# A change to a kernel

A Trainium2 kernel in raw Bass. Each change is traced through the code before it is run; then its result is given, and at the end why.

## The inputs

From the reference program:

~~~python
kernel_name = 'mk_adj_ffn_d4_adj_r2_8b2232'
~~~

The reference program's inputs, by name, type and shape:

~~~text
x: float32 [64, 128, 128]
adj: float32 [64, 128, 128]
L0_gnn_W_rel: float32 [128, 128]
L0_gnn_b_rel: float32 [128]
L0_gnn_W_root: float32 [128, 128]
L0_gnn_ln_gamma: float32 [128]
L0_gnn_ln_beta: float32 [128]
L0_ffn_U_i: float32 [128, 128]
L0_ffn_V_i: float32 [128, 128]
L0_ffn_b_i: float32 [128]
L0_ffn_U_f: float32 [128, 128]
L0_ffn_V_f: float32 [128, 128]
L0_ffn_b_f: float32 [128]
L0_ffn_U_c: float32 [128, 128]
L0_ffn_V_c: float32 [128, 128]
L0_ffn_b_c: float32 [128]
L0_ffn_U_o: float32 [128, 128]
L0_ffn_V_o: float32 [128, 128]
L0_ffn_b_o: float32 [128]
L1_gnn_weight: float32 [256, 128]
L1_gnn_bias: float32 [128]
L1_ffn_Wr: float32 [128, 8]
L1_ffn_br: float32 [8]
L1_ffn_W1: float32 [8, 128, 256]
L1_ffn_b1: float32 [8, 256]
L1_ffn_W2: float32 [8, 256, 128]
L1_ffn_b2: float32 [8, 128]
L1_ffn_gamma: float32 [128]
L1_ffn_beta: float32 [128]
L2_gnn_Wq: float32 [128, 128]
L2_gnn_Wk: float32 [128, 128]
L2_gnn_Wv: float32 [128, 128]
L2_gnn_Wo: float32 [128, 128]
L2_gnn_bo: float32 [128]
L2_ffn_Wr: float32 [128, 8]
L2_ffn_W1s: float32 [128, 512]
L2_ffn_b1s: float32 [512]
L2_ffn_W2s: float32 [512, 128]
L2_ffn_b2s: float32 [128]
L2_ffn_W1p: float32 [8, 128, 512]
L2_ffn_b1p: float32 [8, 512]
L2_ffn_W2p: float32 [8, 512, 128]
L2_ffn_b2p: float32 [8, 128]
L3_gnn_weight: float32 [128, 128]
L3_gnn_bias: float32 [128]
L3_ffn_router_w: float32 [32, 128]
L3_ffn_router_b: float32 [32]
L3_ffn_W1: float32 [32, 128, 32]
L3_ffn_b1: float32 [32, 32]
L3_ffn_W2: float32 [32, 32, 128]
L3_ffn_b2: float32 [32, 128]
~~~

## The kernel

This version passes the check below. Parts that the changes do not touch are left out, as marked.

~~~python
import concourse.bass as bass
from concourse import mybir
from contextlib import ExitStack
FP32 = mybir.dt.float32
INT32 = mybir.dt.int32
UINT32 = mybir.dt.uint32
ALU = mybir.AluOpType
ACT = mybir.ActivationFunctionType
AX = mybir.AxisListType
P = 128
B, T, H = 64, 128, 128
G = 4
NG = B // G
GW = G * T
# ... lines 15 to 24 left out
E2, F2 = 8, 512
# ... lines 26 to 32 left out
def pipelined(eng, n, parts):
    depth = max(lag for lag, _ in parts)
    first = depth + 2 + depth % 2
# ... lines 36 to 47 left out
def in_turn(n, parts):
    depth = max(lag for lag, _ in parts)
    for j in range(n + depth):
        for lag, emit in parts:
            if 0 <= j - lag < n:
                emit(j - lag)
def unrolled(n, parts):
    in_turn(n, [(lag, lambda i, emit=emit: emit(i, i % 2, i // 2)) for lag, emit in parts])
def reused(eng, sem, i, lag, per=1):
    if isinstance(i, int) and i < lag:
        return
    eng.wait_ge(sem, (i - (lag - 1)) * per)
def program(nc, a, out):
    ctx = ExitStack()
    with ctx:
        def sb(name, shape, dt=FP32):
            return ctx.enter_context(nc.sbuf_tensor(name, shape, dt))
# ... lines 65 to 68 left out
        def lb(name, shape, dt=FP32):
            return layers[0].enter_context(nc.sbuf_tensor(name, shape, dt))
# ... lines 71 to 80 left out
        X = sb("X", [P, B * H])
        AT = sb("AT", [P, B * T])
        FEAT = sb("FEAT", [P, B * T])
        AUX = sb("AUX", [P, B * T + B])
        EXP = sb("EXP", [P, 6144])
        BANKS = ctx.enter_context(nc.psum_tensor("BANKS", [P, 8, 512], FP32))
        PS = [BANKS[:, k, :] for k in range(8)]
        ident = sb("ident", [P, P])
# ... lines 89 to 108 left out
        def cols(t, i, w=GW, at=0, n=None):
            n = w if n is None else n
            return t[:, i * w + at:i * w + at + n] if isinstance(i, int) else t[:, bass.ds(i * w + at, n)]
# ... lines 112 to 120 left out
        setup = type("Signals", (), {n: ctx.enter_context(nc.semaphore("setup_" + n)) for n in ("zero", "const", "load")})
# ... lines 122 to 149 left out
        with nc.Block() as block:
            @block.gpsimd
            def _(pool):
                pool.memset(ident[:], 0.0).then_inc(s.zero, 1)
# ... lines 154 to 169 left out
        s = sems("l0", "in0 in1 adjT_ps adjT raw mv var rstd t1 t2 t3 t3b t4 r2 xn x1 h_ps hT hw_ps hw conv relu back x2 "
# ... lines 171 to 175 left out
        with nc.Block() as block:
            @block.sync
            def _(sp):
                def load(i, par, half):
# ... lines 180 to 182 left out
                    sp.dma_start(cols(X, i).rearrange("p (b j) -> p b j", b=G), dgroup(x_v, i)).then_inc(sin, 16)
                pipelined(sp, NG, [(0, load)])
            @block.vector
            def _(v):
# ... lines 187 to 189 left out
                def norm(i, par, half):
# ... lines 191 to 195 left out
                    v.tensor_tensor(cols(X, i), cols(X, i), WC[:, par], ALU.add).then_inc(s.x1, 1)
                def add(i, par, half):
                    v.wait_ge(s.back, i + 1)
                    v.wait_ge(s.x1, i + 1)
                    v.tensor_tensor(cols(X, i), cols(X, i), PS[4], ALU.add).then_inc(s.x2, 1)
# ... lines 201 to 225 left out
            def _(pe):
# ... lines 227 to 240 left out
                def conv(i, par, half):
# ... lines 242 to 248 left out
                    last.then_inc(s.conv, 1)
# ... lines 250 to 253 left out
                def xT(i, par, half):
                    pe.wait_ge(s.xn2, i + 1)
                    reused(pe, s.xT, i, 1)
                    transpose4(pe, PS[5], WE[:, par], s.x_ps)
# ... lines 258 to 261 left out
            def _(act):
                def adjT(i, par, half):
                    act.wait_ge(s.adjT_ps, i + 1)
                    act.copy(cols(AT, i), PS[0]).then_inc(s.adjT, 1)
                def hT(i, par, half):
                    act.wait_ge(s.h_ps, i + 1)
                    reused(act, s.conv, i, 2)
                    act.activation(WB[:, par], PS[1], ACT.Identity, scale=W["g0"][:], bias=W["be0"][:]).then_inc(s.hT, 1)
                def hw(i, par, half):
                    act.wait_ge(s.hw_ps, i + 1)
                    act.copy(WC2[:, par], PS[2]).then_inc(s.hw, 1)
                def relu(i, par, half):
                    act.wait_ge(s.conv, i + 1)
                    reused(act, s.back, i, 2)
                    act.activation(WD[:, par], PS[3], ACT.Relu, bias=W["b0"][:]).then_inc(s.relu, 1)
                def xT(i, par, half):
                    act.wait_ge(s.x_ps, i + 1)
                    dst = FEAT_v[:, G * i:G * i + G, :] if isinstance(i, int) else FEAT_v[:, bass.ds(i * G, G), :]
                    act.copy(dst, PS[5].rearrange("p (b t) -> p b t", b=G)).then_inc(s.xT, 1)
# ... lines 281 to 371 left out
        s = sems("l1", "w in0 in1 sum inv inv2 adjn adjT_ps adjT h h_ps x1 raw mv var rstd xn x_ps xT xw_ps xw conv relu back x2 "
# ... lines 373 to 379 left out
        with nc.Block() as block:
            @block.sync
            def _(sp):
# ... lines 383 to 385 left out
                def load(i, par, half):
# ... lines 387 to 402 left out
            def _(v):
                def rows(i, par, half):
                    v.wait_ge((s.in0, s.in1)[par], 16 * half + 16)
                    v.reduce_sum(ROWS[:, par, 0, :], STAGE[:, par].rearrange("p (b j) -> p b j", b=G), AX.X).then_inc(s.sum, 1)
# ... lines 407 to 415 left out
                def add(i, par, half):
                    v.wait_ge(s.h_ps, i + 1)
                    v.tensor_tensor(cols(X, i), cols(X, i), PS[0], ALU.add).then_inc(s.x1, 1)
# ... lines 419 to 424 left out
                def add2(i, par, half):
                    v.wait_ge(s.back, i + 1)
                    v.tensor_tensor(cols(X, i), cols(X, i), PS[5], ALU.add).then_inc(s.x2, 1)
# ... lines 428 to 435 left out
            def _(pe):
# ... lines 437 to 444 left out
                def xT(i, par, half):
                    pe.wait_ge(s.xn, i + 1)
                    reused(pe, s.xT, i, 1)
                    transpose4(pe, PS[2], WA[:, par], s.x_ps)
# ... lines 449 to 454 left out
                def conv(i, par, half):
# ... lines 456 to 462 left out
                    last.then_inc(s.conv, 1)
# ... lines 464 to 467 left out
                def feat(i, par, half):
# ... lines 469 to 474 left out
            def _(act):
                def adjT(i, par, half):
                    act.wait_ge(s.adjT_ps, i + 1)
                    reused(act, s.conv, i, 2)
                    act.copy(WC2[:, par], PS[1]).then_inc(s.adjT, 1)
                def xT(i, par, half):
                    act.wait_ge(s.x_ps, i + 1)
                    reused(act, s.conv, i, 2)
                    act.copy(WB[:, par], PS[2]).then_inc(s.xT, 1)
                def xw(i, par, half):
                    act.wait_ge(s.xw_ps, i + 1)
                    reused(act, s.conv, i, 2)
                    act.copy(WC[:, par], PS[3]).then_inc(s.xw, 1)
                def relu(i, par, half):
                    act.wait_ge(s.conv, i + 1)
                    reused(act, s.back, i, 2)
                    act.activation(WD[:, par], PS[4], ACT.Relu, bias=b1g[:]).then_inc(s.relu, 1)
                def feat(i, par, half):
                    act.wait_ge(s.y_ps, i + 1)
# ... lines 494 to 496 left out
                    last.then_inc(s.feat, 1)
                act.wait_ge(s.w, 3 * 16)
                pipelined(act, NG, [(3, relu), (2, xT), (2, adjT), (2, xw), (4, feat)])
        s = sems("route", "w br lg m nm e sm rs rw ld l1 l2 scl sc m2 nm2 e2 sm2 rs2 rw2 top idx d ed den w1 w2 idf "
# ... lines 501 to 522 left out
        with nc.Block() as block:
# ... lines 524 to 537 left out
            def _(pe):
# ... lines 539 to 543 left out
                pe.transpose(PS[2][0:E1, 0:B], R[:, 14, :], ident[0:B, 0:B]).then_inc(s.wdT, 1)
# ... lines 545 to 562 left out
            def _(v):
# ... lines 564 to 567 left out
                v.tensor_reduce(c1[:, 0:1], R[:, 0, :], AX.X, ALU.max, negate=True).then_inc(s.nm, 1)
# ... lines 569 to 581 left out
                v.tensor_reduce(c1[:, 2:3], R[:, 6, :], AX.X, ALU.max, negate=True).then_inc(s.nm2, 1)
# ... lines 583 to 596 left out
                v.reciprocal(R[:, 13, 0:1], R[:, 11, 2:3]).then_inc(s.w1, 1)
                v.wait_ge(s.w1, 1)
# ... lines 599 to 606 left out
                for k in range(2):
                    v.tensor_scalar(DIAG[:, 0, :, k], ident[0:B, 0:B], R[:, 13, k:k + 1], None, ALU.mult).then_inc(s.diag, 1)
# ... lines 609 to 623 left out
        s = sems("ex1", "w0 w1 w2 w3 h_ps gelu y_ps fb bet m1 z raw mv var rstd n x1")
# ... lines 625 to 630 left out
        with nc.Block() as block:
            @block.sync
            def _(sp):
                def load(i):
# ... lines 635 to 641 left out
            def _(pool):
# ... lines 643 to 646 left out
                def beta(i):
                    if i % G == 0:
                        x = cols(X, i // G).rearrange("p (b h) -> p b h", b=G)
                        pool.tensor_tensor(x, x, bet[:].unsqueeze(1).to_broadcast([P, G, H]), ALU.add).then_inc(s.bet, 1)
# ... lines 651 to 659 left out
            def _(pe):
                def up(i):
# ... lines 662 to 667 left out
                    last.then_inc(s.h_ps, 1)
                def down(i):
# ... lines 670 to 673 left out
                    pe.wait_ge(s.gelu, i + 1)
# ... lines 675 to 679 left out
                    last.then_inc(s.y_ps, 1)
# ... lines 681 to 683 left out
            def _(act):
                def gelu(i):
                    act.wait_ge(s.h_ps, i + 1)
# ... lines 687 to 691 left out
                    last.then_inc(s.gelu, 1)
                def first(i):
                    act.wait_ge(s.y_ps, i + 1)
                    reused(act, s.z, i, 2)
                    act.activation(M1[:, i % 2, 0:H], tile(PS[2 + i % 2], 0), ACT.Copy, scale=WBC[:, 2 * i:2 * i + 1]).then_inc(s.m1, 1)
# ... lines 697 to 729 left out
        with nc.Block() as block:
# ... lines 731 to 744 left out
            def _(pool):
# ... lines 746 to 750 left out
                def keep(i, par, half):
                    pool.wait_ge(s.xT, i + 1)
                    pool.tensor_copy(cols(FEAT, i), WB[:, par]).then_inc(s.keep, 1)
                    pool.wait_ge(s.xn, i + 1)
                    x = cols(X, i).rearrange("p (b h) -> p b h", b=G)
                    pool.tensor_tensor(x, x, bo_b[:].unsqueeze(1).to_broadcast([P, G, H]), ALU.add).then_inc(s.x1, 1)
                pool.wait_ge(s.w, 12 * 16)
                pipelined(pool, NG, [(0, dev), (2, keep)])
            @block.vector
            def _(v):
# ... lines 761 to 768 left out
                pipelined(v, NG, [(1, norm), (0, stats)])
            @block.tensor
            def _(pe):
                def xT(i, par, half):
                    pe.wait_ge(s.xn, i + 1)
                    reused(pe, s.xT, i, 1)
                    transpose4(pe, PS[0], WA[:, par], s.x_ps)
# ... lines 776 to 782 left out
                pipelined(pe, NG, [(2, values), (1, xT)])
            @block.scalar
            def _(act):
                def xT(i, par, half):
                    act.wait_ge(s.x_ps, i + 1)
                    reused(act, s.keep, i, 2)
                    reused(act, s.v_ps, i, 2)
                    act.copy(WB[:, par], PS[0]).then_inc(s.xT, 1)
                def values(i, par, half):
                    act.wait_ge(s.v_ps, i + 1)
                    act.copy(cols(VAL, i), PS[1]).then_inc(s.v, 1)
                pipelined(act, NG, [(2, values), (1, xT)])
# ... lines 795 to 802 left out
        with nc.Block() as block:
            @block.gpsimd
            def _(pool):
                pool.memset(VP, 0.0).then_inc(s.zero, 1)
                pool.wait_ge(s.zero, 1)
                def vp(i, par, half):
                    reused(pool, s.pv, i, 2)
                    pool.tensor_copy(VP[:, par, :, 0:HD], cols(VAL, i, H).rearrange("p (h d) -> p h d", h=HEADS)
# ... lines 811 to 813 left out
            def _(pe):
                def qk(i, par, half):
                    reused(pe, s.qk, i, 1)
                    for at, wt in enumerate((WqP, WkP)):
                        for c in range(NC):
                            last = pe.matmul(tile(PS[6], at * NC + c), wt[:, c * HC:(c + 1) * HC, :].rearrange("p h d -> p (h d)"),
                                             cols(FEAT, i, T), start=True, stop=True)
# ... lines 821 to 831 left out
                def transpose(i, par, half):
                    for k in range(2):
# ... lines 834 to 838 left out
                        for n in range(4):
                            last = pe.transpose(tile(PS[4 + k], n), tile(EXS[:, par], 4 * k + n), ident[:])
# ... lines 841 to 865 left out
            def _(act):
                def qk(i, par, half):
                    act.wait_ge(s.qk_ps, i + 1)
                    reused(act, s.score, i, 2, 2)
                    act.copy(QKS[:, par], PS[6]).then_inc(s.qk, 1)
# ... lines 871 to 881 left out
            def _(v):
                def tops(i, par, half):
                    reused(v, s.ex, i, 2, 2)
                    for k in range(2):
                        v.wait_ge(s.score, 2 * i + k + 1)
                        v.tensor_reduce(NEGMAX[:, par, 4 * k:4 * k + 4].rearrange("p (j c) -> p j c", j=2),
                                        BANKS[:, 2 * k:2 * k + 2, 0:NC * T].rearrange("p j (c t) -> p j c t", c=NC),
                                        AX.X, ALU.max, negate=True).then_inc(s.top, 1)
                def weigh(i, par, half):
                    reused(v, s.pv, i, 2)
                    for k in range(2):
                        v.wait_ge(s.pT, 2 * i + k + 1)
                        adj = cols(AT, i, T).unsqueeze(1).to_broadcast([P, 4, T])
# ... lines 895 to 903 left out
                def add(i, par, half):
                    v.wait_ge(s.y, i + 1)
                    v.tensor_tensor(cols(X, i, H), cols(X, i, H), PS[4][:, 0:H], ALU.add).then_inc(s.x1, 1)
                pipelined(v, B, [(1, tops), (2, weigh), (2, divide), (3, add)])
        layer()
        s = sems("rt2", "w blank ctab raw mv var rstd xn x_ps xT lg_ps lg top idx idf d th w2 oh m ms car rk rb pp pf pos ids twin sent "
                        "sent0 sent1 sent2 sent3 sent4 sent5 sent6 h_ps gelu y add")
# ... lines 911 to 916 left out
        OH = lb("OH", [P, NG, G, 2, E2])
        PFA = lb("PFA", [P, NG, G, 2])
# ... lines 919 to 926 left out
        B1P = lb("B1P", [E2, F2])
        B2BC = lb("B2BC", [P, E2, H])
        B2SH = lb("B2SH", [P, H])
        ROW2 = H + 1
        R_SEND = 7
# ... lines 932 to 937 stand in the diff
        HSH = EXP[:, 0:2 * C2 * GW].rearrange("p (a n) -> p a n", a=2)
        CAP2 = B * T + P
        NONE2 = lb("NONE2", [P, H + 2 * E2])
        ROWS2 = E2 * CAP2 + E2 * P
        sent2 = nc.dram_tensor("scratch_sent2", (ROWS2, ROW2), FP32, kind="Internal").ap()
        NT2 = 2 * B * T // P + E2
        made2 = nc.dram_tensor("scratch_made2", (2 * B * T + 2 * E2 * P, H), FP32, kind="Internal").ap()
        load_sh = ctx.enter_context(nc.semaphore("load_sh"))
        load_e2 = ctx.enter_context(nc.semaphore("load_e2"))
        with nc.Block() as block:
            @block.sync
            def _(sp):
                sp.dma_start(wr2[:], a["L2_ffn_Wr"]).then_inc(s.w, 16)
# ... lines 951 to 956 stand in the diff
                             a["L2_ffn_b2p"].rearrange("e d -> (e d)").partition_broadcast(P)).then_inc(load_e2, 16)
                sp.dma_start(B2SH[:], a["L2_ffn_b2s"].partition_broadcast(P)).then_inc(load_e2, 16)
                sp.wait_ge(s.ctab, 4)
                for k in range(E2):
                    sp.dma_start(sent2[E2 * CAP2 + k * P:E2 * CAP2 + (k + 1) * P, :], NONE2[:, E2 + k:E2 + k + ROW2]).then_inc(s.blank, 16)
                sp.wait_ge(s.blank, 1 + E2 * 16)
            @block.gpsimd
            def _(pool):
# ... lines 965 to 974 left out
                def send(i):
                    pool.wait_ge(s.pos, i + 1)
                    pool.wait_ge(s.twin, i + 1)
                    for k in range(G):
                        b = G * i + k
                        for n in range(2):
                            pool.indirect_dma_start(out=sent2, out_offset=bass.IndirectOffsetOnAxis(ap=POS[:, n, b:b + 1], axis=0),
                                                    in_=OUTBOX[:, i % R_SEND, n, k, :], in_offset=None).then_inc(s_sent[i % R_SEND], 16)
                in_turn(NG, [(0, dev), (6, send)])
                for r in range(R_SEND):
                    pool.wait_ge(s_sent[r], 2 * G * 16 * len(range(r, NG, R_SEND)))
            @block.tensor
            def _(pe):
                def xT(i):
                    pe.wait_ge(s.xn, i + 1)
                    reused(pe, s.xT, i, 1)
                    for k in range(G):
                        last = pe.transpose(tile(PS[0], k), OUTBOX[:, i % R_SEND, 0, k, 0:H], ident[:])
                    last.then_inc(s.x_ps, 1)
                def logits(i):
# ... lines 995 to 999 left out
                def up(i):
                    if i == 0:
                        pe.wait_ge(load_sh, 3 * 16)
                    for c in range(C2):
                        u = i * C2 + c
                        reused(pe, s.gelu, u, 2)
                        pe.matmul(PS[2 + c % 2], W1_sh[:, c * P:(c + 1) * P], WB[:, i % 2], start=True, stop=True
                                  ).then_inc(s.h_ps, 1)
                def down(i):
                    pe.wait_ge(s.gelu, (i + 1) * C2)
# ... lines 1010 to 1015 left out
                def rank(i):
# ... lines 1017 to 1022 left out
                    for k in range(G - 1):
                        rest = MR[:, i % 4, k, :].unsqueeze(1).to_broadcast([P, G - 1 - k, E2])
                        pe.matmul(PS[6][:, (k + 1) * E2:G * E2].rearrange("p (g e) -> p g e", e=E2), ones[:], rest,
                                  start=False, stop=False, skip_group_check=True)
                    before = CAR[:, i % 4, :].unsqueeze(1).to_broadcast([P, G, E2])
# ... lines 1028 to 1031 left out
                in_turn(NG, [(1, xT), (2, logits), (2, up), (5, rank), (3, down)])
            @block.scalar
            def _(act):
                def xT(i):
                    act.wait_ge(s.x_ps, i + 1)
                    reused(act, s.h_ps, i, 2, C2)
                    reused(act, s.lg_ps, i, 2)
                    act.copy(WB[:, i % 2], PS[0]).then_inc(s.xT, 1)
                def twin(i):
                    act.wait_ge(s.xn, i + 1)
                    act.copy(OUTBOX[:, i % R_SEND, 1, :, 0:H], OUTBOX[:, i % R_SEND, 0, :, 0:H]).then_inc(s.twin, 1)
                def gelu(i):
# ... lines 1044 to 1046 left out
                    for c in range(C2):
                        act.wait_ge(s.h_ps, i * C2 + c + 1)
                        act.activation(HSH[:, i % 2, c * GW:(c + 1) * GW], PS[2 + c % 2], ACT.Gelu,
                                       bias=b1_2[:, c:c + 1]).then_inc(s.gelu, 1)
# ... lines 1051 to 1053 left out
                in_turn(NG, [(1, xT), (3, th), (2, gelu), (2, twin)])
            @block.vector
            def _(v):
                def stats(i):
                    statistics(v, i, i % 2, STATS, MV, s.raw, s.mv)
                def norm(i):
# ... lines 1060 to 1064 left out
                    for k in range(G):
                        last = v.tensor_scalar(OUTBOX[:, slot, 0, k, 0:H], cols(X, G * i + k, H), MV[:, par, k, 0:1],
# ... lines 1067 to 1082 left out
                def choice(i):
# ... lines 1084 to 1090 left out
                    v.tensor_tensor(OH[:, i], iota8[:].unsqueeze(1).unsqueeze(1).to_broadcast([P, G, 2, E2]),
                                    IDXG[:, par].unsqueeze(3).to_broadcast([P, G, 2, E2]), ALU.is_equal).then_inc(s.oh, 1)
# ... lines 1093 to 1096 left out
                    v.reduce_sum(MS[:], MR[:, ring].rearrange("p g e -> p e g"), AX.X).then_inc(s.ms, 1)
                    v.wait_ge(s.ms, i + 1)
                    v.tensor_tensor(CAR[:, (i + 1) % 4, :], CAR[:, ring, :], MS[:], ALU.add).then_inc(s.car, 1)
                def place(i):
# ... lines 1101 to 1104 left out
                    v.tensor_tensor(PP[:], OH[:, i], RB[:].unsqueeze(2).to_broadcast([P, G, 2, E2]), ALU.mult).then_inc(s.pp, 1)
                    v.wait_ge(s.pp, i + 1)
                    v.reduce_sum(PFA[:, i], PP[:], AX.X).then_inc(s.pf, 1)
                    v.wait_ge(s.pf, i + 1)
                    v.tensor_copy(POS[:, :, G * i:G * i + G].rearrange("p n g -> p g n"), PFA[:, i]).then_inc(s.pos, 1)
                def add(i):
                    v.wait_ge(s.y, i + 1)
                    v.tensor_tensor(cols(X, i), cols(X, i), PS[4 + i % 2], ALU.add).then_inc(s.add, 1)
# ... lines 1113 to 1123 stand in the diff
        XTI = FEAT[:, 1100:1100 + 3 * P].rearrange("p (a n) -> p a n", a=3)
        YO = FEAT[:, 1500:1500 + R_OUT * H].rearrange("p (a n) -> p a n", a=R_OUT)
        HR = FEAT[:, 4096:4096 + R_H * F2].rearrange("p (a n) -> p a n", a=R_H)
        W1R = FEAT[:, 6144:6144 + R_W * F2].rearrange("p (a n) -> p a n", a=R_W)
        GE = room(0, NT2 * E2).rearrange("p (t e) -> p t e", e=E2)
        PRP = room(1200, NT2 * E2).rearrange("p (t e) -> p t e", e=E2)
        TT = room(2400, NT2)
        PREV, TOE, DD, ROWF, ONEH = (room(2600 + 200 * k, NT2) for k in range(5))
        BT = room(4096, C2 * NT2).rearrange("p (c t) -> p c t", c=C2)
# ... lines 1133 to 1140 left out
        EOF = lb("EOF", [P, NT2])
        EOFI = lb("EOFI", [P, NT2], INT32)
        ROWI = lb("ROWI", [P, NT2], INT32)
        with nc.Block() as block:
            @block.gpsimd
            def _(pool):
                pool.iota(TT, [[1, NT2]], base=0, channel_multiplier=0, allow_small_or_imprecise_dtypes=True)
# ... lines 1148 to 1152 left out
                def send(t):
                    pool.wait_ge(s.y, t + 1)
                    pool.indirect_dma_start(out=made2, out_offset=bass.IndirectOffsetOnAxis(ap=XI_I[:, t % R_IN, H:ROW2], axis=0),
                                            in_=YO[:, t % R_OUT, :], in_offset=None).then_inc(s_out[t % R_OUT], 16)
                in_turn(NT2, [(0, send)])
                for k in range(R_OUT):
                    pool.wait_ge(s_out[k], 16 * (NT2 // R_OUT))
            @block.sync
            def _(sp):
                def load(t):
                    r = sp.value_load(ROWI[0:1, t:t + 1]).with_bounds(min_val=0, max_val=ROWS2 - P)
# ... lines 1164 to 1181 stand in the diff
                pe.wait_ge(s.oneh, 1)
                for c in range(C2):
                    last = pe.matmul(PS[6 + c // 2][:, (c % 2) * 256:(c % 2) * 256 + NT2], B1P[:, c * P:(c + 1) * P], ONEH[0:E2, :],
                                     start=True, stop=True)
                last.then_inc(s.bb, 1)
                def turn(t):
                    pe.wait_ge(s_in[t % R_IN], 16 * (t // R_IN + 1))
                    reused(pe, s.xT, t, 2)
# ... lines 1190 to 1196 stand in the diff
                                         XTI[:, t % 3, :], start=True, stop=True)
                    last.then_inc(s.h_ps, 1)
                def down(t):
                    e = pe.value_load(EOFI[0:1, t:t + 1]).with_bounds(min_val=0, max_val=E2 - 1)
                    pe.wait_ge(s.gelu, t + 1)
                    reused(pe, s.y, t, 2)
                    for c in range(C2):
                        last = pe.matmul(PS[4 + t % 2][:, 0:H], tile(HR[:, t % R_H], c),
# ... lines 1205 to 1211 stand in the diff
            def _(act):
                def gelu(t):
                    act.wait_ge(s.h_ps, t + 1)
                    reused(act, s.y_ps, t, R_H)
                    for c in range(C2):
# ... lines 1217 to 1224 stand in the diff
                v.tensor_tensor(ZROW[:], PS[7][:, 0:E2], EBASE[:, 0, :], ALU.add).then_inc(s.zr, 1)
                v.tensor_scalar(AI[:], PS[7][:, 0:E2], float(P - 1), None, ALU.add).then_inc(s.ai, 1)
                v.wait_ge(s.ai, 1)
                v.tensor_scalar(BI[:], AI[:], 7, None, ALU.arith_shift_right).then_inc(s.bi, 1)
# ... lines 1229 to 1232 left out
                v.tensor_tensor(CUP[:], TRI[:], NTF[:].unsqueeze(1).to_broadcast([P, E2, E2]), ALU.mult).then_inc(s.cu, 1)
                v.wait_ge(s.cu, 1)
                v.reduce_sum(CUM[:], CUP[:], AX.X).then_inc(s.cu, 1)
                v.wait_ge(s.cu, 2)
                v.tensor_tensor(GE, TT.unsqueeze(2).to_broadcast([P, NT2, E2]), CUM[:].unsqueeze(1).to_broadcast([P, NT2, E2]),
                                ALU.is_ge).then_inc(s.ge, 1)
                v.wait_ge(s.ge, 1)
                v.reduce_sum(TOE, GE, AX.X).then_inc(s.sel, 1)
                v.tensor_tensor(PRP, GE, NTF[:].unsqueeze(1).to_broadcast([P, NT2, E2]), ALU.mult).then_inc(s.prp, 1)
                v.wait_ge(s.prp, 1)
                v.reduce_sum(PREV, PRP, AX.X).then_inc(s.prv, 1)
# ... lines 1244 to 1249 left out
                v.tensor_copy(EOFI[:], EOF[:]).then_inc(s.ex, 1)
                v.wait_ge(s.dd, 1)
                v.tensor_scalar(DD, DD, float(P), None, ALU.mult).then_inc(s.dd, 1)
                v.wait_ge(s.dd, 2)
                v.scalar_tensor_tensor(ROWF, TOE, float(CAP2), DD, ALU.mult, ALU.add).then_inc(s.row, 1)
# ... lines 1255 to 1269 stand in the diff
                    if t >= R_OUT:
                        v.wait_ge(s_out[t % R_OUT], 16 * (t // R_OUT))
# ... lines 1272 to 1278 stand in the diff
                       "shift1 sent0 sent1 sent2 sent3 sent4 sent5 sent6")
        s_got = (s.got0, s.got1, s.got2)
        GOT = EXP[:, 0:3 * 2 * GW].rearrange("p (a n k) -> p a n k", a=3, n=2)
        dw = lb("dw", [H, H])
# ... lines 1283 to 1314 left out
        with nc.Block() as block:
            @block.sync
            def _(sp):
# ... lines 1318 to 1337 left out
                in_turn(NG, [(0, fetch), (2, later)])
                sp.wait_ge(s.blank, 1 + E3 * 16)
            @block.gpsimd
            def _(pool):
# ... lines 1342 to 1357 left out
                def send(i):
                    pool.wait_ge(s.pos, i + 1)
                    pool.wait_ge(s.twin, i + 1)
                    for k in range(G):
                        b = G * i + k
                        pool.indirect_dma_start(out=sent3, out_offset=bass.IndirectOffsetOnAxis(ap=POS3[:, b:b + 1], axis=0),
                                                in_=OUTBOX3[:, i % R_SEND3, k, :], in_offset=None).then_inc(s_sent3[i % R_SEND3], 16)
                in_turn(NG, [(0, dev), (2, dev2), (6, send)])
                for r in range(R_SEND3):
# ... lines 1367 to 1372 stand in the diff
                    transpose4(pe, PS[0], WA[:, i % 2], s.x_ps)
                def support(i):
                    pe.wait_ge(s.xT, i + 1)
                    reused(pe, s.sw, i, 1)
                    for k in range(G):
                        last = pe.matmul(tile(PS[1], k), tile(WB[:, i % 2], k), dw[:], start=True, stop=True)
                    last.then_inc(s.sw_ps, 1)
                def conv(i):
                    bank = PS[2 + i % 2]
                    reused(pe, s.x1, i, 2)
                    pe.matmul(bank.rearrange("p (g h) -> p g h", g=G), ones[0:1, :], b3row[:].unsqueeze(1).to_broadcast([1, G, H]),
                              start=True, stop=False, skip_group_check=True)
                    pe.wait_ge(s.sw, i + 1)
                    for k in range(G):
                        last = pe.matmul(tile(bank, k), cols(AT, i, GW, k * T, T), tile(WC2[:, i % 2], k),
                                         start=False, stop=(k == G - 1), skip_group_check=True)
                    last.then_inc(s.conv, 1)
                def feat(i):
                    pe.wait_ge(s.xn2, i + 1)
                    reused(pe, s.f, i, 1)
                    for k in range(G):
                        last = pe.transpose(tile(PS[4], k), tile(WE[:, i % 2], k), ident[:])
                    last.then_inc(s.f_ps, 1)
                def logits(i):
                    pe.wait_ge(s.f, i + 1)
                    reused(pe, s.idx, i, 1)
                    pe.matmul(PS[5][:, 0:G * E3].rearrange("p (g e) -> p g e", g=G), ones[0:1, :],
                              rbrow[:].unsqueeze(1).to_broadcast([1, G, E3]), start=True, stop=False, skip_group_check=True)
# ... lines 1401 to 1404 left out
                def rank(i):
# ... lines 1406 to 1411 left out
                    for k in range(G - 1):
                        rest = HOT[:, i % 4, k, :].unsqueeze(1).to_broadcast([P, G - 1 - k, E3])
                        pe.matmul(PS[6][:, (k + 1) * E3:G * E3].rearrange("p (g e) -> p g e", e=E3), ones[:], rest,
                                  start=False, stop=False, skip_group_check=True)
                    before = CAR3[:, i % 4, :].unsqueeze(1).to_broadcast([P, G, E3])
                    pe.matmul(dst.rearrange("p (g e) -> p g e", e=E3), ones[:], before,
                              start=False, stop=True, skip_group_check=True).then_inc(s.rk, 1)
# ... lines 1419 to 1425 stand in the diff
                    act.wait_ge(s.shift1, i + 1)
                    reused(act, s.x_ps, i, 2)
                    for k in range(G):
                        last = act.activation(tile(WA[:, i % 2], k), cols(X, G * i + k, H), ACT.Identity,
                                              scale=RS[:, i % 2, 1, k:k + 1], bias=NB3[:, i % 2, k:k + 1])
                    last.then_inc(s.xn, 1)
                def xT(i):
                    act.wait_ge(s.x_ps, i + 1)
                    reused(act, s.sw_ps, i, 2)
                    act.copy(WB[:, i % 2], PS[0]).then_inc(s.xT, 1)
                def support(i):
                    act.wait_ge(s.sw_ps, i + 1)
                    reused(act, s.conv, i, 2)
                    act.copy(WC2[:, i % 2], PS[1]).then_inc(s.sw, 1)
                def norm2(i):
# ... lines 1441 to 1443 left out
                    for k in range(G):
                        last = act.activation(tile(WE[:, par], k), cols(X, G * i + k, H), ACT.Identity,
                                              scale=OUTBOX3[:, slot, k, H:H + 1], bias=OUTBOX3[:, slot, k, H + 1:H + 2])
                    last.then_inc(s.xn2, 1)
                    act.copy(OUTBOX3[:, slot, :, 0:H], cols(X, i).rearrange("p (k h) -> p k h", k=G)).then_inc(s.twin, 1)
                def feat(i):
                    act.wait_ge(s.f_ps, i + 1)
                    reused(act, s.lg_ps, i, 2)
                    act.copy(WF[:, i % 2], PS[4]).then_inc(s.f, 1)
                in_turn(NG, [(1, norm), (1, xT), (1, support), (3, norm2), (3, feat)])
            @block.vector
            def _(v):
                def combine(i):
                    v.wait_ge(s_got[i % 3], 2 * 16 * (i // 3 + 1))
                    for n in range(2):
                        for k in range(G):
                            b = G * i + k
                            x = cols(X, b, H)
# ... lines 1462 to 1472 left out
                def add(i):
                    v.wait_ge(s.conv, i + 1)
                    v.scalar_tensor_tensor(cols(X, i), PS[2 + i % 2], 0.0, cols(X, i), ALU.max, ALU.add).then_inc(s.x1, 1)
# ... lines 1476 to 1496 left out
                def choice(i):
# ... lines 1498 to 1500 left out
                    v.tensor_tensor(HOT[:, ring], iota32[:].unsqueeze(1).to_broadcast([P, G, E3]),
                                    IDX3[:, par, :, 0].unsqueeze(2).to_broadcast([P, G, E3]), ALU.is_equal).then_inc(s.hot, 1)
                    v.wait_ge(s.hot, i + 1)
                    v.reduce_sum(MS3[:], HOT[:, ring].rearrange("p g e -> p e g"), AX.X).then_inc(s.ms, 1)
                    v.wait_ge(s.ms, i + 1)
                    v.tensor_tensor(CAR3[:, (i + 1) % 4, :], CAR3[:, ring, :], MS3[:], ALU.add).then_inc(s.car, 1)
                def place(i):
# ... lines 1508 to 1513 left out
                    v.reduce_sum(PF3[:, i % 2, :], PP3[:], AX.X).then_inc(s.pf, 1)
# ... lines 1515 to 1526 left out
                in_turn(NG, [(1, shift1), (3, shift), (0, combine), (0, stats), (6, place), (5, choice), (2, add), (4, top)])
        s = sems("ex3", "tot ai bi nt b0 tri cu zr blank ge sel prp prv ex dd row oh flip oneh tab bb bt xn t_ps xT h_ps h hT_ps hT y_ps y "
                        "in0 in1 in2 in3 in4 in5 in6 in7 in8 in9 in10 in11 in12 in13 in14 in15 in16 in17 in18 in19 in20 in21 in22 in23 out0 out1 out2 out3 out4 out5 w2a w2b w2c diag b2sel b2out b2a b2b b2c")
# ... lines 1530 to 1535 left out
        s_out3 = (s.out0, s.out1, s.out2, s.out3, s.out4, s.out5)
# ... lines 1537 to 1545 left out
        W2D3 = AUX[:, 0:3 * GW].rearrange("p (a n) -> p a n", a=3)
        B2S3 = AUX[0:1, 1536:1536 + 3 * GW].rearrange("p (a n) -> p a n", a=3)
        B2SEL3 = AUX[0:NT3, 3072:3072 + H]
# ... lines 1549 to 1563 left out
        with nc.Block() as block:
            @block.gpsimd
            def _(pool):
                pool.iota(PIDX3[:], [[0, 1]], base=0, channel_multiplier=1, allow_small_or_imprecise_dtypes=True)
                pool.memset(TRI3, 1.0).then_inc(s.b0, 1)
                pool.memset(AUX[:, 0:3 * GW], 0.0).then_inc(s.diag, 1)
# ... lines 1570 to 1572 left out
                def send(t):
                    pool.wait_ge(s.y, t // 4 + 1)
                    pool.indirect_dma_start(out=out_rows, out_offset=bass.IndirectOffsetOnAxis(ap=XI3_I[:, t % R3, H + 2:ROW3], axis=0),
                                            in_=YO3[:, t % R3, :], in_offset=None, bounds_check=B * T - 1, oob_is_err=False).then_inc(s_out3[t // 4 % RG3], 16)
                in_turn(NT3, [(0, send)])
# ... lines 1578 to 1580 left out
            def _(sp):
                def load(t):
                    r = sp.value_load(ROWI3[0:1, t:t + 1]).with_bounds(min_val=0, max_val=ROWS3 - P)
                    if t >= R3:
                        sp.wait_ge(s_out3[t // 4 % RG3], 4 * 16 * (t // R3))
                    sp.dma_start(XI3[:, t % R3, :], sent3[bass.ds(r, P), :]).then_inc(s_in3[t % R3], 16)
                sp.wait_ge(s.zr, 1)
                for e in range(0, E3 // 2):
                    r = sp.value_load(ZROW3[0:1, e:e + 1]).with_bounds(min_val=0, max_val=ROWS3 - P)
                    sp.dma_start(sent3[bass.ds(r, P), :], NONE3[:, e:e + ROW3]).then_inc(s.blank, 16)
# ... lines 1591 to 1595 left out
                def bias(t):
                    q = t // 4
                    if t % 4 == 3:
                        reused(sp, s.y_ps, q, 3)
                        sp.dma_start(B2S3[:, q % 3, :], picked3[4 * q:4 * q + 4, :].rearrange("(o k) d -> o (k d)", o=1)
                                     ).then_inc(s_b3[q % 3], 16)
                in_turn(NT3, [(0, load), (2, bias)])
            @block.tensor
            def _(pe):
                pe.matmul(PS[7][:, 0:E3], ones[:], CAR3[:, NG % 4, :], start=True, stop=True).then_inc(s.tot, 1)
                pe.wait_ge(load_e3, 3 * 16)
                pe.wait_ge(s.oh, 1)
                pe.transpose(PS[5][0:E3, 0:NT3], OHT3[0:NT3, :], ident[0:NT3, 0:NT3])
                pe.transpose(PS[5][0:1, 128:128 + NT3], EOF3[0:NT3, :], ident[0:NT3, 0:NT3])
                pe.wait_ge(s.row, 1)
                pe.transpose(PS[5][0:1, 256:256 + NT3], ROWF3[0:NT3, :], ident[0:NT3, 0:NT3]).then_inc(s.flip, 1)
# ... lines 1612 to 1616 left out
                def turn(t):
                    pe.wait_ge(s.xn, t + 1)
                    reused(pe, s.xT, t, 2)
                    pe.transpose(PS[t % 2][:, 0:P], XN3[:, t % 4, :], ident[:]).then_inc(s.t_ps, 1)
                def keep_warm(t):
                    pe.matmul(PS[5][:, 0:P], ident[:], W1_3[:, 0:P], start=True, stop=True)
                def up(t):
# ... lines 1624 to 1628 left out
                    pe.matmul(PS[2 + q % 2][:, j * F3:(j + 1) * F3], XT3[:, t % 4, :], W1_3[:, bass.ds(e * F3, F3)],
                              start=True, stop=True).then_inc(s.h_ps, 1)
                def flip(t):
                    q = t // 4
                    if t % 4 == 3:
                        pe.wait_ge(s.h, q + 1)
                        reused(pe, s.hT, q, 2)
                        pe.transpose(tile(PS[4], q % 2), HRAW[:, q % 2, :], ident[:]).then_inc(s.hT_ps, 1)
                def down(t):
                    q = t // 4
                    if t % 4 == 3:
# ... lines 1640 to 1644 left out
                        pe.matmul(PS[6 + q % 2], HT3[:, q % 2, :], W2D3[:, q % 3, :], start=False, stop=True).then_inc(s.y_ps, 1)
# ... lines 1646 to 1649 left out
            def _(act):
# ... lines 1651 to 1664 left out
                for e in range(E3 // 2, E3):
                    r = act.value_load(ZROW3[0:1, e:e + 1]).with_bounds(min_val=0, max_val=ROWS3 - P)
                    act.dma_start(sent3[bass.ds(r, P), :], NONE3[:, e:e + ROW3]).then_inc(s.blank, 16)
# ... lines 1668 to 1672 left out
            def _(v):
# ... lines 1674 to 1682 left out
                v.tensor_tensor(CUP3, TRI3, NTF3[:].unsqueeze(1).to_broadcast([P, E3, E3]), ALU.mult).then_inc(s.cu, 1)
                v.wait_ge(s.cu, 1)
                v.reduce_sum(CUM3[:], CUP3, AX.X).then_inc(s.cu, 1)
# ... lines 1686 to 1689 left out
                v.reduce_sum(TOE3, LE3, AX.X).then_inc(s.sel, 1)
                v.wait_ge(s.prp, 1)
                v.reduce_sum(PREV3, PRP3, AX.X).then_inc(s.prv, 1)
# ... lines 1693 to 1714 left out
                def xT(t):
                    v.wait_ge(s.t_ps, t + 1)
                    reused(v, s.h_ps, t, 4)
                    v.tensor_copy(XT3[:, t % 4, :], PS[t % 2][:, 0:P]).then_inc(s.xT, 1)
                def raw(t):
                    q = t // 4
                    if t % 4 == 3:
                        v.wait_ge(s.h_ps, t + 1)
                        reused(v, s.hT_ps, q, 2)
                        v.tensor_copy(HRAW[:, q % 2, :], PS[2 + q % 2][:, 0:P]).then_inc(s.h, 1)
                def result(t):
                    q = t // 4
                    if t % 4 == 3:
                        v.wait_ge(s.y_ps, q + 1)
# ... lines 1729 to 1758 left out
~~~

## The check

Each version is built for the chip and then run in the instruction-level simulator with its race detector on. The run must end, and the outputs must be finite and agree with the reference within bounds. A version can fail by a data race, a semaphore race, a deadlock, NaN or inf, wrong values, a read of memory that it has not written, or a refusal by the build. The simulator fills memory that was never written with NaN and refuses most reads of bytes that still belong to an earlier tile. The race detector takes semaphore waits and drains, with what follows from them, as order. Queue order serves between TensorE's matmuls and transposes, except in the row-tile case below; on another engine it does not order a compute instruction's write after an earlier compute instruction's read, whatever the distance. It also counts as data races, when nothing orders them, two engines on one PSUM bank and 32-partition quadrant, reads included; two matmuls from different row tiles of one tiling mode into one bank and quadrant; and two Pool instructions in which different Q7 cores both read or both write the same 16 partitions, the cores being counted from each operand's start partition. A wait on an engine's compute instruction covers its earlier compute instructions. Most reads of SBUF or PSUM bytes last written under another tensor's name are refused, padding included.

## Change 1, to the kernel above

~~~diff
--- before.py
+++ after.py
@@ -932,6 +932,7 @@
         s_sent = (s.sent0, s.sent1, s.sent2, s.sent3, s.sent4, s.sent5, s.sent6)
         OUTBOX = FEAT[:, 0:R_SEND * 2 * G * ROW2].rearrange("p (a n k w) -> p a n k w", a=R_SEND, n=2, k=G)
         OUTBOX_I = FEAT[:, 0:R_SEND * 2 * G * ROW2].bitcast(INT32).rearrange("p (a n k w) -> p a n k w", a=R_SEND, n=2, k=G)
+        W1_2 = AUX[:, 0:E2 * F2].rearrange("p (e f) -> p e f", e=E2)
         IDS = lb("IDS", [P, 2, B], INT32)
         W2_2 = AUX[:, E2 * F2:2 * E2 * F2].rearrange("p (c d) -> p c d", d=H)
         W1_sh, W2_sh = WC[:, 0], WC[:, 1].rearrange("p (c d) -> p c d", d=H)
@@ -951,6 +952,7 @@
                 sp.dma_start(W1_sh, a["L2_ffn_W1s"]).then_inc(load_sh, 16)
                 sp.dma_start(W2_sh, a["L2_ffn_W2s"].rearrange("(c p) d -> p c d", p=P)).then_inc(load_sh, 16)
                 sp.dma_start(b1_2[:], a["L2_ffn_b1s_T"]).then_inc(load_sh, 16)
+                sp.dma_start(W1_2, a["L2_ffn_W1p"].rearrange("e d f -> d e f")).then_inc(load_e2, 16)
                 sp.dma_start(W2_2, a["L2_ffn_W2p"].rearrange("e (c p) d -> p (e c) d", p=P)).then_inc(load_e2, 16)
                 sp.dma_start(B1P[:], a["L2_ffn_b1p"]).then_inc(load_e2, 16)
                 sp.dma_start(B2BC[:].rearrange("p e d -> p (e d)"),
@@ -1113,11 +1115,10 @@
                 v.wait_ge(s.ctab, 4)
                 in_turn(NG, [(1, norm), (0, stats), (3, top), (6, place), (4, choice), (4, add)])
         s = sems("ex2", "tot sh zr blank b0 ai bi nt tri cu ge sel prp prv dd row ex oneh bb bt b2 tab in0 in1 in2 in3 in4 in5 t_ps xT h_ps "
-                        "gelu y_ps y out0 out1 out2 out3 out4 out5 out6 out7 w1a w1b w1c w1d in6 in7")
+                        "gelu y_ps y out0 out1 out2 out3 out4 out5 out6 out7 w1 in6 in7")
         R_IN, R_OUT, R_H, R_W = 8, 8, 3, 4
         s_in = (s.in0, s.in1, s.in2, s.in3, s.in4, s.in5, s.in6, s.in7)
         s_out = (s.out0, s.out1, s.out2, s.out3, s.out4, s.out5, s.out6, s.out7)
-        s_w1 = (s.w1a, s.w1b, s.w1c, s.w1d)
         room = lambda at, n: EXP[:, at:at + n]
         XI = FEAT[:, 0:R_IN * ROW2].rearrange("p (a n) -> p a n", a=R_IN)
         XI_I = FEAT[:, 0:R_IN * ROW2].bitcast(INT32).rearrange("p (a n) -> p a n", a=R_IN)
@@ -1164,18 +1165,13 @@
                     if t >= R_IN:
                         sp.wait_ge(s_out[t % R_OUT], 16 * (t // R_OUT))
                     sp.dma_start(XI[:, t % R_IN, :], sent2[bass.ds(r, P), :]).then_inc(s_in[t % R_IN], 16)
-                def first(t):
-                    e = sp.value_load(EOFI[0:1, t:t + 1]).with_bounds(min_val=0, max_val=E2 - 1)
-                    reused(sp, s.h_ps, t, R_W)
-                    sp.dma_start(W1R[:, t % R_W, :], a["L2_ffn_W1p"][bass.ds(e, 1)].rearrange("o d f -> (o d) f")
-                                 ).then_inc(s_w1[t % R_W], 16)
                 sp.wait_ge(s.zr, 1)
                 for e in range(E2):
                     r = sp.value_load(ZROW[0:1, e:e + 1]).with_bounds(min_val=0, max_val=ROWS2 - P)
                     sp.dma_start(sent2[bass.ds(r, P), :], NONE2[:, e:e + ROW2]).then_inc(s.blank, 16)
                 sp.wait_ge(s.tab, 1)
                 sp.wait_ge(s.blank, E2 * 16)
-                in_turn(NT2, [(0, load), (1, first)])
+                in_turn(NT2, [(0, load)])
             @block.tensor
             def _(pe):
                 pe.matmul(PS[7][:, 0:E2], ones[:], CAR[:, NG % 4, :], start=True, stop=True).then_inc(s.tot, 1)
@@ -1190,7 +1186,7 @@
                     pe.transpose(PS[t % 2][:, 0:P], XI[:, t % R_IN, 0:H], ident[:]).then_inc(s.t_ps, 1)
                 def up(t):
                     pe.wait_ge(s.xT, t + 1)
-                    pe.wait_ge(s_w1[t % R_W], 16 * (t // R_W + 1))
+                    pe.wait_ge(s.w1, t + 1)
                     reused(pe, s.gelu, t, 2)
                     for c in range(C2):
                         last = pe.matmul(tile(PS[2 + t % 2], c), W1R[:, t % R_W, c * P:(c + 1) * P],
@@ -1205,7 +1201,7 @@
                                          W2_2.rearrange("p c d -> p (c d)")[:, bass.ds(e * F2 + c * H, H)],
                                          start=(c == 0), stop=(c == C2 - 1))
                     last.then_inc(s.y_ps, 1)
-                pe.wait_ge(load_e2, 4 * 16)
+                pe.wait_ge(load_e2, 5 * 16)
                 pe.wait_ge(s.tab, 1)
                 in_turn(NT2, [(0, turn), (1, up), (2, down)])
             @block.scalar
@@ -1217,8 +1213,12 @@
                         last = act.activation(tile(HR[:, t % R_H], c), tile(PS[2 + t % 2], c), ACT.Gelu,
                                               bias=BT[:, c, t:t + 1])
                     last.then_inc(s.gelu, 1)
+                def xT(t):
+                    act.wait_ge(s.t_ps, t + 1)
+                    reused(act, s.h_ps, t, 3)
+                    act.copy(XTI[:, t % 3, :], PS[t % 2][:, 0:P]).then_inc(s.xT, 1)
                 act.wait_ge(s.bt, 1)
-                in_turn(NT2, [(1, gelu)])
+                in_turn(NT2, [(0, xT), (1, gelu)])
             @block.vector
             def _(v):
                 v.wait_ge(s.tot, 1)
@@ -1255,15 +1255,15 @@
                 v.wait_ge(s.ex, 2)
                 v.wait_ge(s.row, 1)
                 v.tensor_copy(ROWI[:], ROWF).then_inc(s.tab, 1)
-                v.wait_ge(load_e2, 4 * 16)
+                v.wait_ge(load_e2, 5 * 16)
                 v.tensor_tensor(B2BC[:], B2BC[:], B2SH[:].unsqueeze(1).to_broadcast([P, E2, H]), ALU.add).then_inc(s.b2, 1)
                 v.wait_ge(s.bb, 1)
                 v.tensor_copy(BT[:, 0:2, :], PS[6].rearrange("p (c t) -> p c t", c=2)[:, :, 0:NT2])
                 v.tensor_copy(BT[:, 2:4, :], PS[7].rearrange("p (c t) -> p c t", c=2)[:, :, 0:NT2]).then_inc(s.bt, 1)
-                def xT(t):
-                    v.wait_ge(s.t_ps, t + 1)
-                    reused(v, s.h_ps, t, 3)
-                    v.tensor_copy(XTI[:, t % 3, :], PS[t % 2][:, 0:P]).then_inc(s.xT, 1)
+                def first(t):
+                    e = v.value_load(EOFI[0:1, t:t + 1]).with_bounds(min_val=0, max_val=E2 - 1)
+                    reused(v, s.h_ps, t, R_W)
+                    v.tensor_copy(W1R[:, t % R_W, :], W1_2[:, bass.ds(e, 1), :].rearrange("p a f -> p (a f)")).then_inc(s.w1, 1)
                 def result(t):
                     e = v.value_load(EOFI[0:1, t:t + 1]).with_bounds(min_val=0, max_val=E2 - 1)
                     v.wait_ge(s.y_ps, t + 1)
@@ -1272,7 +1272,7 @@
                     v.tensor_tensor(YO[:, t % R_OUT, :], PS[4 + t % 2][:, 0:H],
                                     B2BC[:].rearrange("p e d -> p (e d)")[:, bass.ds(e * H, H)], ALU.add).then_inc(s.y, 1)
                 v.wait_ge(s.b2, 1)
-                in_turn(NT2, [(0, xT), (2, result)])
+                in_turn(NT2, [(0, first), (3, result)])
         layer()
         s = sems("l3", "w raw mv var rstd xn x_ps xT sw_ps sw conv x1 raw2 mv2 var2 rstd2 nb xn2 ids twin f_ps f "
                        "lg_ps lg top idx idf hot ms car rk rb pp pf pos neg posw dw dws g1 ctab got0 got1 got2 half used blank "
@@ -1367,6 +1367,8 @@
                     pool.wait_ge(s_sent3[r], G * 16 * len(range(r, NG, R_SEND3)))
             @block.tensor
             def _(pe):
+                def keep_warm(i):
+                    pe.matmul(PS[7], ident[:], cols(X, 0), start=True, stop=True)
                 def xT(i):
                     pe.wait_ge(s.xn, i + 1)
                     reused(pe, s.xT, i, 1)
@@ -1419,7 +1421,8 @@
                 pe.wait_ge(s.w, 4 * 16)
                 pe.wait_ge(s.dws, 1)
                 pe.wait_ge(s.ctab, 2)
-                in_turn(NG, [(2, conv), (1, xT), (5, rank), (4, logits), (1, support), (3, feat)])
+                in_turn(NG, [(2, conv), (0, keep_warm), (1, xT), (0, keep_warm), (5, rank), (0, keep_warm), (4, logits),
+                             (1, support), (0, keep_warm), (3, feat)])
             @block.scalar
             def _(act):
                 def norm(i):
~~~

### Trace

1. The hunks in order.
 - rt2 names: adds `W1_2 = AUX[:, 0:4096]` viewed as 8 x 512.
 - rt2 sync: adds a fifth DMA on `load_e2`, filling `W1_2`.
 - ex2 semaphores: w1a to w1d become `w1`; the `s_w1` tuple goes.
 - ex2 sync: `first` (DMA of one expert's weights into `W1R`) is removed.
 - ex2 tensor: `up` waits on `s.w1` at t+1; the `load_e2` wait becomes 5*16.
 - ex2 scalar: gains `xT` (PS[t%2] to `XTI`), lag 0 before gelu.
 - ex2 vector: loses `xT`, gains `first` (copy `W1_2` to `W1R`); `result` moves from lag 2 to 3; its `load_e2` wait becomes 5*16.
 - l3 tensor: adds `keep_warm`, a matmul of `ident` with `cols(X, 0)` into PS[7], placed four times in the turn list.

2. `W1_2` space and load. AUX has 64*128+64 = 8256 columns. `W1_2` takes 0 to 4095 and `W2_2` 4096 to 8191, so they do not meet. The source, rearranged "e d f -> d e f", has 128 partitions, 8 experts and runs of 512, matching the destination. Does the count match the wait? The increments are W1_2, W2_2, B1P, B2BC and B2SH: five times 16 = 80. Both `wait_ge(load_e2, 5 * 16)` lines ask for the full 80, so every one of those loads has landed. Other users of AUX in rt2, if any, are in lines left out.

3. The new vector `first`. Who writes what it reads? `W1_2` is covered by the vector's own `v.wait_ge(load_e2, 5 * 16)`. `EOFI` is written by `v.tensor_copy(EOFI[:], EOF[:]).then_inc(s.ex, 1)`, and `v.wait_ge(s.ex, 2)` stands before the loop. The copy is SBUF to SBUF, [128, 512] on both sides, legal on VectorE. `W1R` is FEAT 6144 to 8191, four slots of 512. `XI` ends at 8*129 = 1032, `XTI` is 1100 to 1483, `YO` 1500 to 2523, `HR` 4096 to 5631; none meets it.

4. `W1R` reuse. At t=0 to 3 no wait is made. At t=4, `reused(v, s.h_ps, t, R_W)` waits h_ps >= 1, so up(0), the last reader of slot 0, is complete. At t=135 it waits h_ps >= 132, that is up(131), which read slot 3. The reader waits `s.w1 >= t + 1`, incremented by the vector alone, once per t in order. Both directions close.

5. The moved `xT`. The scalar waits t_ps >= t+1 before reading PS[t%2]. `turn` rewrites that bank only after `reused(pe, s.xT, t, 2)`. `XTI` has three slots; `reused(act, s.h_ps, t, 3)` at t=3 waits h_ps >= 1, so slot 0's reader has finished. gelu reads PS[2 + t % 2], a different bank. The loop is behind `act.wait_ge(s.bt, 1)`, whose increment does not need the loop.

6. Is there a cycle in ex2?
 - Vector runs first(0), first(1), first(2), then first(3), result(0). result(0) needs y_ps >= 1, from down(0) in PE step 2 after turn(2) and up(1).
 - up(1) needs w1 >= 2, given by first(1), and xT(1), given in scalar step 1.
 - turn(2) needs xT >= 1. down(0) needs gelu >= 1, in scalar step 1.
 - At a middle step 50, first(50) needs up(46); result(47) needs down(47), which stands after up(48). w1 reaches 49 with first(48), two steps earlier. down(47) needs y >= 46, that is result(45), at vector step 48.
 - The tail: result(135) at step 138 needs down(135), and all 136 firsts are done by then.
 No wait points back at a later instruction.

7. `send` and `load` in ex2. `XI` slots are released by `s_out[t % R_OUT]`, untouched here. The removed `first` on sync took an h_ps wait and the s_w1 increments with it; that h_ps wait guarded only `W1R`, now guarded on the vector as in step 4.

8. l3 `keep_warm` operands. `cols(X, 0)` is an integer index, so X[:, 0:512]; output PS[7] is 512 fp32, one 2 KiB bank. Moving operand 128 x 512, stationary 128 x 128: legal. The printed l3 users of PSUM are PS[0] to PS[6], so PS[7] shows no other engine. It takes no wait of its own, and it increments nothing.

9. Who writes X[:, 0:512] in this block? The vector: `add(0)` does `v.scalar_tensor_tensor(cols(X, i), PS[2 + i % 2], 0.0, cols(X, i), ALU.max, ALU.add)`, output X[:, 0:512]. `combine(0)` also names `x = cols(X, b, H)` for b = 0 to 3; its writing line is left out, so `add` is the firm case. Does some wait order the read and this write?

10. PE by hand. j=0: four keep_warm. j=1: keep_warm, xT(0), keep_warm, support(0) late in the list, and further keep_warm. j=2: conv(0) first, then keep_warm(2), xT(1), keep_warm(2), and so on. `add(0)` waits `s.conv >= 1`, the increment on conv(0)'s last matmul. A wait covers that engine's earlier instructions, so the reads at j=0 and j=1 are ordered before add(0). The keep_warm right after conv(0) is later than the increment and is not covered.

11. Could the vector be held by another PE signal? At its step 2 it runs combine(2), stats(2), then add(0). combine waits on `s_got`, a DMA count; stats takes no printed PE wait, and any needed PE work would precede conv(0) or gate on x1, which add(0) itself produces. In the other direction, the keep_warm(2) behind conv(0) has no wait on `s.x1`; the first PE wait on it is `reused(pe, s.x1, i, 2)` in conv(2) at j=4. So the matmul reads X[:, 0:512] while the vector may be writing it, with nothing in between. The Trainium skill's architecture overview says the engines run in parallel and meet only through semaphores.

12. Does it matter that the product in PS[7] is never read? The values stay right, yet two accesses to the same SBUF bytes, one a write, remain unordered. Waiting readers of X elsewhere, such as norm on the scalar, are not altered.

13. Weighing: the ex2 rework closes on all its printed waits. The l3 matmul on live `cols(X, 0)` conflicts with add(0) on every schedule, since no edge exists. The forecast is a data race on X in the l3 block.

Verdict before the run: it fails with a data race (chance of passing: 4 in 100).

### Result

The version failed with a data race.

~~~text
RaceCondition: Single-core race (core 0)
WRITE(X) without proper synchronization with prior op READ(X) which is PE instruction #6543, but this WRITE is only synchronized with PE instructions through #6538.
Prior Instruction I-27632 :  PE Matmult out=[dt.float32@BANKS_set+3584:[[4096, 128], [1, 512]]] in=[dt.float32@X_set:[[8192, 128], [1, 512]], dt.float32@ident_set:[[128, 128], [1, 128]]] start_tensor_calc=True stop_tensor_calc=True tile_size=(128, 128) tile_position=(0, 0) 
Current Instruction I-28681 : DVE TensorScalarPtr wait:S[l3_got0]>=32 out=[dt.float32@X_set:[[8192, 128], [1, 128]]] in=[dt.float32@EXP_set:[[6144, 128], [1, 128]], dt.float32@GATES_set:[[128, 128], [1, 1]], dt.float32@X_set:[[8192, 128], [1, 128]]] op0=AluOpType.mult reverse0=False op1=AluOpType.add reverse1=False apply_transpose=False is_tensor_scalar_addr=False is_scalar_tensor_tensor=True is_tensor_tensor_scan=False negate_second_output=False 
~~~

## Trying a fix

Step 9 found the missing order on `cols(X, 0)`, though it held only `add(0)` firm. The printed WRITE is its other candidate, `combine(0)`: `got0>=32` is 2 * 16 and covers PE only through #6538, while PE #6543 is the `keep_warm` READ into PS[7]. A block-constant operand is needed.

~~~diff
--- before.py
+++ after.py
@@ -1369,5 +1369,5 @@
             def _(pe):
                 def keep_warm(i):
-                    pe.matmul(PS[7], ident[:], cols(X, 0), start=True, stop=True)
+                    pe.matmul(PS[7], ident[:], cols(AT, 0), start=True, stop=True)
                 def xT(i):
                     pe.wait_ge(s.xn, i + 1)
~~~

`cols(AT, 0)` is also 128 x 512 fp32, filled in l0, and `conv` already reads it here without a wait for a writer, so no l3 engine likely writes it. X then has no early TensorE reader. The open risks are a left-out l3 line that writes AT or touches PS[7], and a later fault hidden so far. Space and semaphore counts stay unchanged, so a pass is likely. Chance of passing: 88 in 100.

The patched version passed the check.

The run confirms that no race is left on X or AT under the check; the patched version was not run on a chip. It cures the fault: the filler matmul keeps its four places and shares no bytes with a printed `l3` writer. Nothing is given up. That nothing writes AT was a guess at left-out lines. The message says that the WRITE is ordered after PE through #6538; it does not say that `got0>=32` gives that order, as the text before the patch has it. That text also credits step 9 with finding the missing order: step 9 only asks for it, and step 11 answers for `add(0)`.

## Why change 1 failed

The rule is the check's: semaphore waits and drains give order. Before the change no printed `l3` matmul or transpose read X, so for X's sake the vector's updates needed no wait on TensorE. Now `combine(0)` writes bytes that a `keep_warm` reads, and no wait orders that write after the read. The Trainium skill's architecture overview calls unsynced concurrent access a real hazard. On a chip, though, the stray product goes to PS[7], which no printed `l3` line reads, and the read alters nothing in X; so likely only the checker objects (not run).

The trace in hindsight. The outcome was right by a partly different pair. Steps 8 and 9 decided it: `keep_warm` takes no wait and reads live X. Step 9 set `combine(0)` aside because its writing line is left out and took `add` as the firm case; the reported write is `combine(0)`, two turns earlier. The `add(0)` pair of step 10 is also unordered in the printed lines but is not the one reported. Step 11's "At its step 2 it runs combine(2), stats(2), then add(0)" omits `shift1(1)`, which the list places first. The patched version removes both pairs, and the ex2 rework of steps 2 to 7 stands in it.

To carry over. When a filler matmul is added only to keep TensorE busy, check every writer of its operand in that block, the earliest turn first, and ask which semaphore wait or drain orders each write before or after the read; a discarded result does not exempt the read.
